# A change to a kernel

A Trainium2 kernel in raw Bass. Each change is traced through the code before it is run; then its result is given, and at the end why.

## The inputs

From the reference program:

~~~python
kernel_name = 'mk_flamingo_gated_d2_seqx_r8_927d6c'
~~~

The reference program's inputs, by name, type and shape:

~~~text
x: float32 [2, 512, 128]
ctx_1024: float32 [2, 154, 128]
g_xattn: float32 [2]
g_ffn: float32 [2]
L0_xattn_Wq: float32 [128, 1024]
L0_xattn_Wk: float32 [128, 1024]
L0_xattn_Wv: float32 [128, 1024]
L0_xattn_Wo: float32 [1024, 128]
L0_xattn_bo: float32 [128]
L0_xattn_q_gamma: float32 [64]
L0_xattn_q_beta: float32 [64]
L0_xattn_k_gamma: float32 [64]
L0_xattn_k_beta: float32 [64]
L0_ffn_w_router: float32 [8, 128]
L0_ffn_w_gate: float32 [256, 128]
L0_ffn_w_down: float32 [8, 128, 256]
L1_xattn_fm_w: float32 [8, 8]
L1_xattn_fm_b: float32 [8]
L1_xattn_fc_w: float32 [128, 256]
L1_xattn_fc_b: float32 [128]
L1_ffn_Wr: float32 [128, 8]
L1_ffn_br: float32 [8]
L1_ffn_W1: float32 [8, 128, 512]
L1_ffn_b1: float32 [8, 512]
L1_ffn_W2: float32 [8, 512, 128]
L1_ffn_b2: float32 [8, 128]
~~~

## The kernel

This version passes the check below. Parts that the changes do not touch are left out, as marked.

~~~python
from contextlib import ExitStack
import numpy as np
import concourse.bass as bass
from concourse import mybir
ALU = mybir.AluOpType
ACT = mybir.ActivationFunctionType
AX = mybir.AxisListType
F32 = mybir.dt.float32
F16 = mybir.dt.float16
BF16 = mybir.dt.bfloat16
U32 = mybir.dt.uint32
P = 128
B, N, D = 2, 512, 128
M = 154
KA, KC, KCP = 128, 26, 32
KW = KA + KCP
TB = N // P
T = B * TB
NH, HD = 16, 64
G = 4
NG = NH // G
GT = B * NG
EPS = 1e-5
# ... lines 24 to 26 left out
FD = 16
R1 = 32
NB = (N * B + E1 * (P - 1)) // P
WS = 64.0
ROWW = 2 * D + 1
ROW = {}
# ... lines 33 to 37 left out
ROWS = _at
def build(nc, x_d, out_d, rows_d, ident_d, tri_d, ctx_d, wq_d, wk_d, wv_d, wo_d, cols_d, fmq_d, unused_d,
          wgate_d, wdown_d, wrouter_d, fcw_d, wr_d, w1_d, b1_d, w2_d, b2_d):
    with ExitStack() as ctx:
        def sb(name, shape, dt=F32):
            return ctx.enter_context(nc.sbuf_tensor(name, shape, dt))
        def sem(name):
            return ctx.enter_context(nc.semaphore(name))
# ... lines 46 to 64 left out
        def row(name):
            a, b = ROW[name]
            return rows[:, a:b]
# ... lines 68 to 89 left out
        mx0 = sb("mx0", [P, 2, TB, R1], F16)
        mx0T = sb("mx0T", [P, 2, N // G], F16)
        ones16 = sb("ones16", [P, R1], F16)
        onesblk = sb("onesblk", [P, P], F16)
# ... lines 94 to 158 left out
        xs_d = nc.dram_tensor("sorted_tokens", (NB * P, ROWW), F32, kind="Internal").ap()
        ps = ctx.enter_context(nc.psum_tensor("ps", [P, 8, 512], F32))
# ... lines 161 to 238 left out
        s_proj = sem("projection_in_psum")
        s_sqr = sem("squares")
        s_ss = sem("square_sums")
        s_ry = sem("head_rsqrt")
        s_km = sem("keys_normalised")
        s_km2 = sem("keys_doubled")
        s_vh = sem("values_hi")
        s_vl = sem("values_lo")
        s_kt = sem("keys_transposed")
        s_kf = sem("keys_f32")
        s_kh = sem("keys_hi")
        s_kl = sem("keys_lo")
        s_qn = sem("queries_normalised")
        s_qh = sem("queries_hi")
        s_ql = sem("queries_lo")
        s_ones = sem("constant_columns")
        s_vz0 = sem("value_tables_set")
        s_mz = sem("maxima_table_zeroed")
        s_fin = sem("out_stored")
        s_qt = sem("queries_transposed")
        s_qea = sem("queries_out_act")
        s_qed = sem("queries_out_dve")
        s_s1 = sem("scores_for_max")
        s_mx = sem("maxima")
        s_mt = sem("maxima_transposed")
        s_md = sem("maxima_in_stacks")
        s_s2 = sem("scores")
        s_e = sem("exps")
        s_eh = sem("exps_hi")
        s_el = sem("exps_lo")
        s_pv = sem("weighted_values")
        s_st = sem("sums_transposed")
        s_o0 = sem("heads_normalised")
        s_wo = sem("attention_projected")
        s_mv = sem("ln_statistics")
        s_bo = sem("bias_added")
        s_x = sem("residual_updated")
        JOBS = (("kv", 0), ("kv", 1), ("q", 0), ("q", 1), ("q", 2), ("q", 3), ("kv", 2), ("kv", 3),
                ("q", 4), ("q", 5), ("q", 6), ("q", 7))
        NJ = len(JOBS)
        KTJOB = (3, 4, 5, 6, 9, 10, 11, 12)
        PROJ = []
        for _n in range(NJ):
            kind, i = JOBS[_n]
            PROJ.append(("k" if kind == "kv" else "q", i))
            if _n and JOBS[_n - 1][0] == "kv":
                PROJ.append(("km", JOBS[_n - 1][1]))
            if kind == "kv":
                PROJ.append(("v", i))
        def tail_values(part, b, j):
            lo = R1 * j
            return vcb0[lo:lo + KC, part, NG * b:NG * b + NG, :, lo:lo + R1]
        def tail_of(pv, j):
            return pv.rearrange("p (g j) (a d) -> p g j a d", j=G, a=2)[R1 * j:R1 * j + KC, :, j]
        def job_of(what, i):
            return JOBS.index(("q" if what == "q" else "kv", i))
        def pair(n):
            b = 2 * (n % 3)
            return ps[:, b:b + 2, :]
        def pair_of(what, i):
            return pair(PROJ.index((what, i)))
        q_stack = qs.rearrange("p t h a d -> p t h (a d)")
        def busy(pe, bank, n):
            for _ in range(n):
                pe.matmul(ps[:, bank, :], ident16[:], ident16[:].unsqueeze(1).to_broadcast([P, N // P, P]), start=True, stop=True)
        def groups():
            return range(-2, GT + 1)
        def where(g, j):
            return G * g + j, g // NG, G * (g % NG) + j
        def q_bank(g, half):
            return 4 if g == 0 and half else 5
        SLOTS = (0, 1, 2, G, 3)
        SL = len(SLOTS)
        def s_bank(n):
            return 2 + n % 2
        def attention_pe(pe):
            def scores_for_max(g, j):
                i, b, h = where(g, j)
                if j == 0:
                    pe.wait_ge(s_qed, g + 1)
                if j == 2:
                    pe.wait_ge(s_qea, g + 1)
                for half in range(2):
                    if i:
                        pe.wait_ge(s_mx, 2 * (i - 1) + half + 1)
                    for u in range(2):
                        t = 2 * half + u
                        last = pe.matmul(ps[:, half, u * M:u * M + M], qT[:, g % 3, j, t * P:t * P + P],
                                         kT[:, 0, b, h, 0:M], start=True, stop=True)
                    last.then_inc(s_s1, 1)
            def scores(g, n):
                slot = SLOTS[n]
                n += SL * g
                if slot == 0:
                    pe.wait_ge(s_md, 64 * (g + 1))
                if n >= 2:
                    pe.wait_ge(s_eh, n - 1)
                for w in range(2):
                    if slot < G:
                        i, b, h = where(g, slot)
                        last = pe.matmul(ps[:, s_bank(n), :], kT[:, w, b, h, 0:KA], qT[:, g % 3, slot, :],
                                         start=(w == 0), stop=(w == 1))
                    else:
                        for j in range(G):
                            i, b, h = where(g, j)
                            last = pe.matmul(ps[KCP * j:KCP * j + KCP, s_bank(n), :], kT[:, w, b, h, KA:KW],
                                             qT[:, g % 3, j, :], start=(w == 0), stop=(w == 1),
                                             tile_position=(0, KCP * j))
                last.then_inc(s_s2, 1)
            def queries_in(g, half):
                if g % NG == 0 and half == 0:
                    pe.wait_ge(s_ql, TB * (g // NG + 1))
                    pe.wait_ge(s_kl, NG * (g // NG + 1))
                if g and half:
                    pe.wait_ge(s_qed, g + 1)
                elif g:
                    pe.wait_ge(s_qea, g)
                o = ps[:, q_bank(g, half), :].bitcast(F16)
                for u in range(2):
                    h = G * (g % NG) + 2 * half + u
                    for t in range(TB):
                        last = pe.transpose(o[:, u * N + t * P:u * N + t * P + P],
                                            q_stack[:, TB * (g // NG) + t, h, :], ident16[:])
                last.then_inc(s_qt, 1)
            def summed(g):
                pe.wait_ge(s_el, SL * (g + 1))
                if g:
                    pe.wait_ge(s_st, g)
                for part, e in enumerate((eh, el)):
                    for j in range(G):
                        pe.matmul(ps[R1 * j:R1 * j + R1, 4, :], ones16[:], e[:, g % 2, j, :], start=(part == 0), stop=False,
                                  tile_position=(0, R1 * j))
                for part, e in enumerate((eh, el)):
                    last = pe.matmul(ps[:, 4, :], onesblk[:], e[:, g % 2, G, :], start=False, stop=(part == 1))
                last.then_inc(s_pv, 1)
            def times_values(g, half):
                b = g // NG
                if g:
                    pe.wait_ge(s_o0, 2 * (g - 1) + half + 1)
                for n, (e, v) in enumerate(((eh, 0), (eh, 1), (el, 0))):
                    for j in range(G):
                        h = G * (g % NG) + j
                        pe.matmul(ps[R1 * j:R1 * j + R1, 6 + half, :], va[:, v, b, h, R1 * half:R1 * half + R1],
                                  e[:, g % 2, j, :], start=(n == 0), stop=False, tile_position=(0, R1 * j))
                for n, (e, v) in enumerate(((eh, 0), (eh, 1), (el, 0))):
                    last = pe.matmul(ps[:, 6 + half, :], vcb0[:, v, g, half, :], e[:, g % 2, G, :],
                                     start=False, stop=(n == 2))
                last.then_inc(s_pv, 1)
            def projected(t, out, groups):
                for g in groups:
                    for half in range(2):
                        last = pe.matmul(out, o0[:, g, half, (t % TB) * P:(t % TB + 1) * P],
                                         wo[:, (2 * (g % NG) + half) * P:(2 * (g % NG) + half + 1) * P],
                                         start=(g % NG == 0 and half == 0), stop=(g % NG == NG - 1 and half == 1))
                return last
            for it in groups():
                ahead, now, behind = 0 <= it + 1 < GT, 0 <= it < GT, 0 <= it - 1 < GT
                if it == 0:
                    pe.wait_ge(s_qn, 2 * T)
                    pe.wait_ge(s_mt, 1)
                    busy(pe, 2, 8)
                if now:
                    scores(it, 0)
                if ahead:
                    scores_for_max(it + 1, 1)
                if now:
                    scores(it, 1)
                if ahead:
                    scores_for_max(it + 1, 2)
                if now:
                    scores(it, 2)
                if ahead:
                    scores_for_max(it + 1, 3)
                if behind:
                    summed(it - 1)
                    times_values(it - 1, 0)
                if now:
                    scores(it, 3)
                if it + 2 < GT:
                    queries_in(it + 2, 0)
                if behind:
                    times_values(it - 1, 1)
                if now:
                    scores(it, 4)
                if it + 2 < GT:
                    scores_for_max(it + 2, 0)
                    queries_in(it + 2, 1)
                if it in (GT - 2, GT - 1):
                    pe.wait_ge(s_qea, GT)
                    pe.wait_ge(s_qed, GT)
                    pe.wait_ge(s_o0, 2 * NG)
                    pe.wait_ge(dma["wo"], 16)
                    for t in range(2 * (it - GT + 2), 2 * (it - GT + 2) + 2):
                        projected(t, ps[:, 5, t * P:t * P + P], range(NG)).then_inc(s_wo, 1)
            pe.wait_ge(s_mx, 2 * G * GT)
            pe.wait_ge(s_eh, SL * GT)
            pe.wait_ge(s_o0, 2 * GT - 2)
            for t in range(TB, T):
                projected(t, ps[:, t - TB, 0:D], range(NG, GT - 1))
            pe.wait_ge(s_o0, 2 * GT)
            for t in range(TB, T):
                projected(t, ps[:, t - TB, 0:D], (GT - 1,)).then_inc(s_wo, 1)
        def queries_out(eng, g, half):
            o = ps[:, q_bank(g, half), :].bitcast(F16).rearrange("p (u n) -> p u n", u=2)
            dst = qT[:, g % 3, 2 * half:2 * half + 2, :]
            eng.wait_ge(s_qt, 2 * g + half + 1)
            if half == 1:
                eng.activation(dst, o, ACT.Copy).then_inc(s_qea, 1)
            else:
                eng.tensor_copy(dst, o).then_inc(s_qed, 1)
        def maxima_to_stacks(sp, g):
            sp.wait_ge(s_mt, g + 1)
            for q in range(P // R1):
                sp.dma_start(qT[P - 1:P, g % 3, :, :].rearrange("p j (t q n) -> p (j t) q n", t=TB, q=P // R1)[:, :, q, :],
                             mx0T[R1 * q:R1 * q + G, g % 2, :].rearrange("p (t n) -> p t n", n=R1)).then_inc(s_md, 16)
        def attention_act(act):
            for it in groups():
                if it == 0:
                    act.wait_ge(s_kl, GT)
                for n in range(SL):
                    if not 0 <= it < GT:
                        continue
                    slot, i = SLOTS[n], SL * it + n
                    act.wait_ge(s_s2, i + 1)
                    if it:
                        act.wait_ge(s_el, i - SL + 1)
                    act.activation(e32[:, slot, :], ps[:, s_bank(i), :], ACT.Exp).then_inc(s_e, 1)
                    if it >= 2:
                        act.wait_ge(s_pv, 3 * (it - 1))
                    act.activation(eh[:, it % 2, slot, :], ps[:, s_bank(i), :], ACT.Exp).then_inc(s_eh, 1)
                if it + 2 < GT:
                    queries_out(act, it + 2, 1)
        def attention_pool(pool, beside):
            for g in range(GT):
                for n, slot in enumerate(SLOTS):
                    pool.wait_ge(s_eh, SL * g + n + 1)
                    if g >= 2:
                        pool.wait_ge(s_pv, 3 * (g - 1))
                    pool.tensor_tensor(el[:, g % 2, slot, :], e32[:, slot, :], eh[:, g % 2, slot, :],
                                       ALU.subtract).then_inc(s_el, 1)
                beside(g)
        def attention_dve(dve, link, midway):
            def maxima(g, heads):
                for j in heads:
                    i = G * g + j
                    if j == 0 and g >= 2:
                        dve.wait_ge(s_mt, g - 1)
                    for half in range(2):
                        dve.wait_ge(s_s1, 2 * i + half + 1)
                        dve.tensor_reduce(mx0[:, g % 2, 2 * half:2 * half + 2, j],
                                          ps[:, half, 0:2 * M].rearrange("p (u m) -> p u m", u=2),
                                          AX.X, ALU.max).then_inc(s_mx, 1)
            def maxima_transposed(g):
                dve.wait_ge(s_mx, 2 * G * (g + 1))
                if g >= 2:
                    dve.wait_ge(s_md, 64 * (g - 1))
                dve.transpose(mx0T[:, g % 2, :], mx0[:, g % 2].rearrange("p t r -> p (t r)")).then_inc(s_mt, 1)
            def weighted(g):
                dve.wait_ge(s_pv, 3 * g + 1)
                if g:
                    dve.wait_ge(s_o0, 2 * g)
                dve.transpose(s0T.rearrange("p i r -> p (i r)"), ps[:, 4, :]).then_inc(s_st, 1)
                dve.wait_ge(s_st, g + 1)
                link(dve.reciprocal(rs0[:], s0T[:, :, 0]))
                link(dve.transpose(s0R, rs0[:].unsqueeze(2).to_broadcast([P, N // R1, R1])))
                for half in range(2):
                    if half and g + 3 < GT:
                        queries_out(dve, g + 3, 0)
                    dve.wait_ge(s_pv, 3 * g + half + 2)
                    dve.tensor_tensor(o0[:, g, half, :], ps[:, 6 + half, :], s0R, ALU.mult).then_inc(s_o0, 1)
            dve.wait_ge(s_mz, 1)
            for it in groups():
                if 0 <= it + 1 < GT:
                    maxima(it + 1, range(1, G))
                    maxima_transposed(it + 1)
                if 0 <= it - 1 < GT:
                    weighted(it - 1)
                if it + 2 < GT:
                    if it < 1:
                        queries_out(dve, it + 2, 0)
                    maxima(it + 2, (0,))
                if it == GT - 1:
                    midway()
        def z_bank(g):
            return 5 if g == 1 else 4
        def max_bank(n, u):
            return u if n in (0, 2, 4, 6) else 6 + u
        def max_bank_read(n, u):
            return 2 * (n - (2 if n < 2 * TB else 1)) + u + 1
        def query_features(pe, g):
            if g == 0:
                pe.wait_ge(s_xf, 5)
                pe.wait_ge(dma["fcw"], 16)
            if g == NG:
                pe.wait_ge(s_xf, 6)
            if g == 2:
                pe.wait_ge(s_fq, 1)
            if g >= 3:
                pe.wait_ge(s_ebc, g - 2)
            pe.matmul(ps[:, z_bank(g), :], fmq[:, g % NG].rearrange("p j r -> p (j r)"),
                      xnT[:, N * (g // NG):N * (g // NG) + N], start=True, stop=True).then_inc(s_zq, 1)
        def features_pe(pe):
            def scores_for_max(g, t):
                if t == 0:
                    pe.wait_ge(s_fq, g + 1)
                    if g == 0:
                        pe.wait_ge(s_yw, 2 * T - 2)
                for u in range(2):
                    if g or t >= 2:
                        pe.wait_ge(s_mxb, max_bank_read(TB * g + t, u))
                    lo, hi = 2 * R1 * u, 2 * R1 * u + 2 * R1
                    pe.matmul(ps[:, max_bank(TB * g + t, u), 0:2 * M], qT1[lo:hi, g, t * P:t * P + P], kb[lo:hi, g, 2 * u:2 * u + 2, 0:M],
                              start=True, stop=True, tile_position=(lo, 0)).then_inc(s_s1b, 1)
            def scores(g):
                pe.wait_ge(s_mdb[g % 2], 64 * (g // 2 + 1))
                if g == 0:
                    pe.wait_ge(s_mxb, 2 * 6 + 2)
                    pe.wait_ge(s_yw, 2 * T)
                for j in range(G):
                    if g:
                        pe.wait_ge(s_eb, G * (g - 1) + j + 1)
                    lo, hi = R1 * j, R1 * j + R1
                    pe.matmul(ps[:, j, :], kb[lo:hi, g, j, 0:KA], qT1[lo:hi, g, :], start=True, stop=True,
                              tile_position=(lo, 0)).then_inc(s_sb, 1)
            def scores_c(g):
                pe.wait_ge(s_kc, 1)
                if g:
                    pe.wait_ge(s_ebc, g)
                if g == GT - 2:
                    pe.wait_ge(s_x, 3)
                pe.matmul(ps[:, 4, :], kc[:, g, :], qT1[:, g, :], start=True, stop=True).then_inc(s_sbc, 1)
            def times_values(g):
                b, h = g // NG, G * (g % NG)
                if g == 0:
                    pe.wait_ge(s_fv, 10)
                    pe.wait_ge(s_vz, 5)
                    pe.wait_ge(s_xf, 6)
                else:
                    pe.wait_ge(s_ut, g)
                for j in range(G):
                    pe.wait_ge(s_eb, G * g + j + 1)
                    pe.matmul(ps[R1 * j:R1 * j + R1, 5, :], va1[:, b, h + j, :], e1[g % 2][:, j, :], start=True, stop=False,
                              tile_position=(0, R1 * j))
            def times_tail_values(g):
                pe.wait_ge(s_ebc, g + 1)
                pe.matmul(ps[:, 5, :], vcb[:, g // NG, g % NG, :], e1[g % 2][:, G, :], start=False, stop=True)\
                    .then_inc(s_u1, 1)
            def projected(t, out, groups):
                for g in groups:
                    last = pe.matmul(out, o1[:, g, (t % TB) * P:(t % TB + 1) * P], fcw[:, g % NG],
                                     start=(g % NG == 0), stop=(g % NG == NG - 1))
                return last
            query_features(pe, 1)
            for t in range(TB):
                scores_for_max(0, t)
            query_features(pe, 2)
            pe.wait_ge(s_yw, 2 * T)
            for t in range(TB):
                scores_for_max(1, t)
                busy(pe, 2, 1)
            for it in range(GT + 1):
                now, ahead = it < GT, it + 2 < GT
                if now:
                    scores(it)
                if ahead:
                    scores_for_max(it + 2, 0)
                if now:
                    scores_c(it)
                if ahead:
                    scores_for_max(it + 2, 1)
                if it:
                    times_values(it - 1)
                if ahead:
                    scores_for_max(it + 2, 2)
                if it:
                    times_tail_values(it - 1)
                if ahead:
                    scores_for_max(it + 2, 3)
                if it == 0:
                    ln_pe(pe, 2, 1)
# ... lines 619 to 632 left out
        def maxima_to_rows(sp, g):
            sp.wait_ge(s_mtb, g + 1)
            for q in range(P // R1):
                sp.dma_start(qT1[0:P:R1, g, :].rearrange("p (t q n) -> p t q n", t=TB, q=P // R1)[:, :, q, :],
                             mxT[R1 * q:R1 * q + G, g % 2, :].rearrange("p (t n) -> p t n", t=TB)).then_inc(s_mdb[g % 2], 16)
        def features_act(act, beside, first, late):
            def query_features(g):
                act.wait_ge(s_zq, g + 1)
                act.activation(qT1[:, g, :], ps[:, z_bank(g), :], ACT.Exp, bias=fbias[:, 0:1],
                               scale=cols[:, 0:1]).then_inc(s_fq, 1)
# ... lines 643 to 676 left out
            def weighted(g):
                dve.wait_ge(s_u1, g + 1)
                dve.transpose(u1.rearrange("p i r -> p (i r)"), ps[:, 5, :]).then_inc(s_ut, 1)
                dve.wait_ge(s_ut, g + 1)
                link(dve.reciprocal(rs1[:], u1[:, :, FD]))
                link(dve.tensor_tensor(u2[:, :, 0:FD], u1[:, :, 0:FD], rs1[:].unsqueeze(2).to_broadcast([P, N // R1, FD]),
                                       ALU.mult))
                dve.transpose(o1[:, g, :], u2.rearrange("p i r -> p (i r)")).then_inc(s_o1, 1)
# ... lines 685 to 694 left out
        def ln_count(k, u):
            return 2 * k + u if k else 1
        def ln_tiles(k, u):
            return range(TB * u, TB * u + TB) if k else range(T)
        def ln_bank(k, u):
            return 5 if (k, u) == (2, 1) else 6 + u
        def ln_pe(pe, k, u):
            for t in ln_tiles(k, u):
                pe.wait_ge(s_xn, T * k + t + 1)
                pe.transpose(ps[:, ln_bank(k, t // TB), (t % 4) * P:(t % 4 + 1) * P], pay[:, t, 0:D] if k == 3 else xn[:, t, :],
                             ident[:]).then_inc(s_xt, 1)
        def halves(ap):
            return (ap[:, 0:N], ap[:, N:2 * N])
        def ln_act(act, k, u):
            act.wait_ge(s_xt, T * k + TB * (u + 1))
            act.activation(halves(xnT if k else xnT0)[u], ps[:, ln_bank(k, u), :], ACT.Copy).then_inc(s_xf, 1)
            if k == 1:
                act.activation(halves(xh[:, 0, :])[u], ps[:, 6 + u, :], ACT.Copy).then_inc(s_xhi, 1)
        def ln_dve(dve, u):
            dve.wait_ge(s_xhi, u + 1)
            dve.tensor_tensor(halves(xh[:, 1, :])[u], ps[:, 6 + u, :], halves(xh[:, 0, :])[u],
                              ALU.subtract).then_inc(s_xlo, 1)
        def router_pe(pe, k, u):
            pe.wait_ge(dma["small"], 5 * 16)
            pe.wait_ge(s_xf, 4 * k + 2 + u + 1)
            for t in ln_tiles(1, u):
                last = pe.matmul(ps[:, 5, t * 8:t * 8 + 8], xnT[:, t * P:t * P + P], wrt[:, k, :], start=True, stop=True)
            if u:
                last.then_inc(s_rt, 1)
        LG, EX, GA, MA, MB, KM, CO, TM = range(8)
        def wide(ap):
            return ap.unsqueeze(2).to_broadcast([P, T, 8])
        def iota():
            return rows[:, ROW["iota"][0]:ROW["iota"][1]].unsqueeze(1).to_broadcast([P, T, 8])
# ... lines 729 to 746 left out
                def chosen(out):
                    return dve.scalar_tensor_tensor(out=out, in0=iota(), scalar=-8.0, in1=wide(g1[:, 3, :]), op0=ALU.add,
                                                    op1=ALU.is_equal)
# ... lines 750 to 768 left out
        def gates_act(act, k):
            act.wait_ge(s_gm, k + 1)
            act.activation(gt[:, EX], gt[:, LG], ACT.Exp).then_inc(s_ge, 1)
# ... lines 772 to 811 left out
        def heads(ap):
            return ap.rearrange("p (h d) -> p h d", d=HD)
        def bc(ap, shape, axis):
            return ap.unsqueeze(axis).to_broadcast(shape)
        @block.vector
        def _(dve):
            links = [0]
            reciprocals = [0]
            def link(ins, to=None):
                if to is not None:
                    reciprocals[0] += 1
                    ins.then_inc(to, 1)
                    dve.wait_ge(to, reciprocals[0])
                    return
                links[0] += 1
                ins.then_inc(s_dve, 1)
                dve.wait_ge(s_dve, links[0])
            def rsqrt_newton(y, v, t):
                link(dve.tensor_tensor(t, y, y, ALU.mult))
                link(dve.scalar_tensor_tensor(out=t, in0=t, scalar=-0.5, in1=v, op0=ALU.mult, op1=ALU.mult))
                return dve.scalar_tensor_tensor(out=y, in0=t, scalar=1.5, in1=y, op0=ALU.add, op1=ALU.mult)
            def residual(k, u):
                dve.wait_ge(s_wo, T * k + TB * (u + 1))
                dve.wait_ge(s_bo, 2 * k + 2)
                xs = x[:, TB * u:TB * u + TB, :]
                added = ps[:, 0:TB, 0:D] if u else ps[:, 5 - k, :].rearrange("p (t d) -> p t d", t=TB)
                dve.scalar_tensor_tensor(out=xs, in0=added,
                                         scalar=th[:, k:k + 1], in1=xs, op0=ALU.mult, op1=ALU.add).then_inc(s_x, 1)
                dve.wait_ge(s_x, 2 * k + u + 1)
                statistics_of(range(TB * u, TB * u + TB))
            def statistics_of(tiles):
                for t in tiles:
                    i = dve.bn_stats(st[:, t, :], x[:, t, :])
                link(i)
                for t in tiles:
                    i = dve.bn_aggr(mv[:, t, :], st[:, t, :])
                i.then_inc(s_mv, 1)
            def ln_variance(k, u):
                a, c = ln_tiles(k, u)[0], ln_tiles(k, u)[-1] + 1
                dve.wait_ge(s_mv, ln_count(k, u))
                dve.tensor_scalar(lnv[:, 0, a:c], mv[:, a:c, 1], 1.0, EPS, ALU.mult, ALU.add).then_inc(s_lv, 1)
            def ln_scale(k, u):
                a, c = ln_tiles(k, u)[0], ln_tiles(k, u)[-1] + 1
                dve.wait_ge(s_ly, ln_count(k, u))
                link(rsqrt_newton(lnv[:, 1, a:c], lnv[:, 0, a:c], lnv[:, 2, a:c]))
                for t in ln_tiles(k, u):
                    dve.tensor_scalar(pay[:, t, 0:D] if k == 3 else xn[:, t, :], x[:, t, :], mv[:, t, 0:1], lnv[:, 1, t:t + 1],
                                      ALU.subtract, ALU.mult).then_inc(s_xn, 1)
            def minus_means(w, i):
                link(dve.tensor_reduce(hmean[:, i, :], heads(w), AX.X, ALU.add, negate=True))
                return dve.tensor_scalar(hmean[:, i, :], hmean[:, i, :], 1.0 / HD, None, ALU.mult)
# ... lines 863 to 868 left out
            L = HD - 1
# ... lines 870 to 887 left out
            def counted(ins):
                links[0] += 1
                ins.then_inc(s_dve, 1)
                return links[0]
            def statistics(n):
                now, behind = n < NJ, 0 <= n - 1 < NJ
                if now:
                    kind, i = JOBS[n]
# ... lines 896 to 899 left out
                def summed(half):
                    dve.wait_ge(s_sqr, 2 * n + half + 1)
                    hs = slice(half * NH // 2, (half + 1) * NH // 2)
                    return dve.tensor_reduce(dst[:, hs], heads(sq[:, n % 2, :])[:, hs, :], AX.X, ALU.add)
# ... lines 904 to 918 left out
                    dve.wait_ge(s_dve, scaled)
                    link(dve.scalar_tensor_tensor(out=y, in0=t, scalar=1.5, in1=y, op0=ALU.add, op1=ALU.mult))
            def normalised(n):
                kind, i = JOBS[n]
                if kind == "kv":
                    if i == 2:
                        dve.wait_ge(s_kt, NG)
                    for half in range(2):
                        hs = slice(half * NH // 2, (half + 1) * NH // 2)
                        dve.wait_ge(s_proj, 2 * PROJ.index(("km", i)) + half + 1)
                        dve.tensor_tensor(km[:, i % 2, hs, 0, :], heads(pair_of("km", i)[:, half, :]),
                                          bc(ssk[:, 1, i, hs], [P, NH // 2, HD], 2), ALU.mult).then_inc(s_km, 1)
                else:
                    if i >= 2:
                        dve.wait_ge(s_qh, i - 1)
                        dve.wait_ge(s_ql, i - 1)
                    for half in range(2):
                        hs = slice(half * NH // 2, (half + 1) * NH // 2)
                        dve.tensor_tensor(qn[:, i % 2, hs, :], heads(pair_of("q", i)[:, half, :]),
                                          bc(ssq[:, 1, i, hs], [P, NH // 2, HD], 2), ALU.mult).then_inc(s_qn, 1)
            for n in range(NJ + 2):
                statistics(n)
                if n == 0:
                    dve.wait_ge(dma["wq"], 16)
                    minus_means(wq, 1).then_inc(s_wc, 1)
                if 0 <= n - 1 < NJ:
                    normalised(n - 1)
                if n < NJ and JOBS[n][0] == "kv":
                    c = JOBS[n][1]
                    dve.wait_ge(s_vh, c + 1)
                    pv = pair_of("v", c).rearrange("p a (h d) -> p (a h) d", d=HD)
                    if c % 2:
                        for j in range(G):
                            last = dve.tensor_tensor(tail_values(1, c // 2, j), tail_of(pv, j), tail_values(0, c // 2, j),
                                                     ALU.subtract)
                    else:
                        last = dve.tensor_tensor(va[:, 1, c // 2], pv, va[:, 0, c // 2], ALU.subtract)
                    last.then_inc(s_vl, 1)
                if n == 0:
                    ln_variance(0, 0)
                    ln_scale(0, 0)
            attention_dve(dve, link, lambda: residual(0, 0))
            ln_variance(1, 0)
            ln_scale(1, 0)
            residual(0, 1)
            ln_variance(1, 1)
            ln_dve(dve, 0)
            ln_scale(1, 1)
            ln_dve(dve, 1)
            def hidden_lo(u):
                for c in range(2):
                    dve.wait_ge(s_h0, 2 * u + c + 1)
                    dve.tensor_tensor(hh0[:, c, 1, u * N:u * N + N], hs[:, c, u * N:u * N + N],
                                      hh0[:, c, 0, u * N:u * N + N], ALU.subtract).then_inc(s_l0, 1)
# ... lines 973 to 983 left out
            def after(count):
                dve.wait_ge(s_dve, count)
# ... lines 986 to 1044 left out
            def midway():
                residual(1, 0)
                ln_variance(3, 0)
# ... lines 1048 to 1055 left out
            NBL, FIRST, BASE, END = range(4)
            def w8(ap, axis):
                return ap.unsqueeze(axis).to_broadcast([P, 8, 8])
            link(dve.tensor_tensor(e88[:], w8(total, 2), w8(row("k128"), 1), ALU.is_gt))
            link(dve.tensor_reduce(e8[:, NBL], e88[:], AX.X, ALU.add))
            link(dve.tensor_tensor(e88[:], w8(e8[:, NBL], 1), row("before").rearrange("p (a b) -> p a b", a=8), ALU.mult))
# ... lines 1062 to 1082 left out
            def tokens_lo(q):
                b0, b1 = 4 * q, min(4 * q + 4, NB)
                dve.wait_ge(s_bh, q + 1)
                dve.tensor_tensor(xsT[:, 1, b0 * P:b1 * P], ps[:, 6 + q % 2, 0:(b1 - b0) * P], xsT[:, 0, b0 * P:b1 * P],
                                  ALU.subtract).then_inc(s_bl, 1)
# ... lines 1088 to 1110 left out
        def _(pool):
# ... lines 1112 to 1114 left out
            def cast(dst, src):
                return pool.tensor_scalar(dst, src, 1.0, 0.0, ALU.mult, ALU.add)
# ... lines 1117 to 1143 left out
            pool.memset(km[:, :, :, 1, HD - 1:HD], 0.0).then_inc(s_ones, 1)
            for n in range(NJ + 2):
                if 0 <= n - 1 < NJ and JOBS[n - 1][0] == "kv":
                    c = JOBS[n - 1][1]
                    pool.wait_ge(s_km, 2 * (c + 1))
                    if c == 2:
                        pool.wait_ge(s_kt, NG)
                    cast(km[:, c % 2, :, 1, 0:HD - 1], km[:, c % 2, :, 0, 0:HD - 1]).then_inc(s_km2, 1)
                if 0 <= n - 2 < NJ and JOBS[n - 2][0] == "q":
                    t = JOBS[n - 2][1]
                    pool.wait_ge(s_qh, t + 1)
# ... lines 1155 to 1158 left out
                if n in KTJOB:
                    g = KTJOB.index(n)
                    pool.wait_ge(s_kf, g + 1)
                    b, h = g // NG, G * (g % NG)
                    pool.wait_ge(s_kh, g + 1)
# ... lines 1164 to 1167 left out
            def beside0(g):
                if g == 3:
                    pool.wait_ge(s_tanh, 1)
                    pool.wait_ge(s_xn, T)
                    pool.tensor_scalar(obo[:, 0, :], row("bo"), th[:, 0:1], 0.0, ALU.mult, ALU.add).then_inc(s_bo, 1)
                    pool.wait_ge(s_bo, 1)
                    pool.tensor_tensor(x[:], x[:], obo[:, 0, :].unsqueeze(1).to_broadcast([P, T, D]),
                                       ALU.add).then_inc(s_bo, 1)
            attention_pool(pool, beside0)
            links = [0]
            def link(ins):
                links[0] += 1
                ins.then_inc(s_pool, 1)
                pool.wait_ge(s_pool, links[0])
# ... lines 1182 to 1207 left out
            def weights_lo(e):
                pool.wait_ge(s_wh, e + 1)
                for v in range(2):
                    pool.tensor_tensor(w1s[:, e, 1, 512 * v:512 * v + 512], w1f[:, e % 2, v, :],
                                       w1s[:, e, 0, 512 * v:512 * v + 512], ALU.subtract).then_inc(s_wl, 1)
# ... lines 1213 to 1220 left out
            def scattered(b):
                pool.wait_ge(s_ye, b + 1)
                if b % 4 == 0:
                    pool.wait_ge(s_ii, b // 4 + 1)
                pool.indirect_dma_start(out=out_d, out_offset=bass.IndirectOffsetOnAxis(
                    ap=ids_i[:, b:b + 1], axis=0), in_=ys_rows[:, b, :], in_offset=None, bounds_check=B * N - 1, oob_is_err=False)\
                    .then_inc(s_fin, 16)
            for b in range(NB):
                scattered(b)
        @block.scalar
        def _(act):
            links = [0]
            def link(ins):
                links[0] += 1
                ins.then_inc(s_act, 1)
                act.wait_ge(s_act, links[0])
            def rsqrt_first(y, v):
                link(act.activation(y, v, ACT.Ln))
                return act.activation(y, y, ACT.Exp, scale=-0.5)
            def inverse(k, u):
                a, c = ln_tiles(k, u)[0], ln_tiles(k, u)[-1] + 1
                act.wait_ge(s_lv, ln_count(k, u))
                rsqrt_first(lnv[:, 1, a:c], lnv[:, 0, a:c]).then_inc(s_ly, 1)
# ... lines 1244 to 1246 left out
            act.preload_act_table_set("natural_log_exp_and_others")
            for n in range(NJ + 2):
                if n < NJ:
                    kind, i = JOBS[n]
                    what = "k" if kind == "kv" else "q"
                    if n >= 2:
                        act.wait_ge(s_ss, n - 1)
                    for half in range(2):
                        act.wait_ge(s_proj, 2 * PROJ.index((what, i)) + half + 1)
                        act.activation(sq[:, n % 2, half * 512:half * 512 + 512], pair_of(what, i)[:, half, :],
                                       ACT.Square).then_inc(s_sqr, 1)
                if 0 <= n - 1 < NJ:
                    kind, i = JOBS[n - 1]
                    act.wait_ge(s_ss, n)
                    st_ = ssk if kind == "kv" else ssq
                    rsqrt_first(st_[:, 1, i, :], st_[:, 0, i, :]).then_inc(s_ry, 1)
                if n < NJ and JOBS[n][0] == "kv":
                    c = JOBS[n][1]
                    act.wait_ge(s_proj, 2 * (PROJ.index(("v", c)) + 1))
# ... lines 1266 to 1275 left out
                if n == 1:
                    ln_act(act, 0, 0)
                    ln_act(act, 0, 1)
                if 0 <= n - 2 < NJ and JOBS[n - 2][0] == "q":
                    t = JOBS[n - 2][1]
                    act.wait_ge(s_qn, 2 * (t + 1))
                    act.activation(qs[:, t, :, 0, 0:HD - 1], qn[:, t % 2, :, 0:HD - 1], ACT.Copy).then_inc(s_qh, 1)
                if n in KTJOB:
# ... lines 1284 to 1288 left out
                    act.activation(kf[:, g % 2, :, :].rearrange("p (a h) k -> p a (h k)", a=2),
                                   ps[:, 6:8, 0:2 * KW], ACT.Identity, bias=coc[:]).then_inc(s_kf, 1)
                    act.wait_ge(s_kf, g + 1)
                    b, h = g // NG, G * (g % NG)
                    act.activation(kT[:, 0, b, h:h + G, :], kf[:, g % 2, :, :], ACT.Copy).then_inc(s_kh, 1)
# ... lines 1294 to 1310 left out
            def key_features(r):
                i0, i1 = 3 * r, min(3 * r + 3, GT)
                act.wait_ge(s_zk, r + 1)
                for j in range(G):
                    lo, hi = R1 * j, R1 * j + R1
                    act.activation(kb[lo:hi, i0:i1, j, 0:M],
                                   ps[lo:hi, 6 + r % 2, 0:(i1 - i0) * M].rearrange("p (i m) -> p i m", m=M), ACT.Exp,
                                   bias=fbias[lo:hi, 1:2], scale=cols[lo:hi, 0:1]).then_inc(s_fk, 1)
# ... lines 1319 to 1333 left out
            def weights_hi(e):
                act.wait_ge(dma_e[e % 2], 32 * (e // 2 + 1))
                act.activation(w1s[:, e, 0, :], w1f[:, e % 2].rearrange("p v n -> p (v n)"), ACT.Copy).then_inc(s_wh, 1)
# ... lines 1337 to 1342 left out
            def tokens_hi(q):
                b0, b1 = 4 * q, min(4 * q + 4, NB)
                act.wait_ge(s_bt, q + 1)
                act.activation(xsT[:, 0, b0 * P:b1 * P], ps[:, 6 + q % 2, 0:(b1 - b0) * P], ACT.Copy).then_inc(s_bh, 1)
# ... lines 1347 to 1363 left out
        def _(pe):
# ... lines 1365 to 1367 left out
            def project(n, x, w):
                for half in range(2):
                    banks_free(n - 3, half)
                    pe.matmul(pair(n)[:, half, :], x, w[:, half * 512:half * 512 + 512], start=True, stop=True)\
                        .then_inc(s_proj, 1)
            def keys_transposed(g):
                b, h0 = g // NG, G * (g % NG)
                if g == 0:
                    pe.wait_ge(s_ones, 3)
                    pe.wait_ge(s_xf, 2)
                else:
                    pe.wait_ge(s_kf, g)
                pe.wait_ge(s_km2, 2 * b + 2)
                for j in range(G):
                    for c, (w, at) in enumerate(((KA, 0), (KCP, KA))):
                        o = (j % 2) * KW + at
                        last = pe.transpose(ps[:, 6 + j // 2, o:o + w],
                                            km[0:w, c, h0 + j].rearrange("p a d -> p (a d)"), ident[0:w, 0:w])
                last.then_inc(s_kt, 1)
            def banks_free(n, half):
                if n < 0:
                    return
                what, i = PROJ[n]
                if what == "k":
                    pe.wait_ge(s_sqr, 2 * job_of(what, i) + half + 1)
                elif what == "km":
                    pe.wait_ge(s_km, 2 * i + half + 1)
                elif what == "v":
                    pe.wait_ge(s_vl, i + 1)
                else:
                    pe.wait_ge(s_qn, 2 * i + half + 1)
            pe.wait_ge(dma["ctx"], 16)
            for n, (what, i) in enumerate(PROJ):
                if n == 0:
                    pe.wait_ge(s_wc, 1)
                if (what, i) == ("km", 0):
                    pe.wait_ge(s_wkm, 3)
                if (what, i) == ("v", 0):
                    pe.wait_ge(dma["wv"], 16)
                if (what, i) == ("q", 0):
                    pe.wait_ge(s_xf, 1)
                    pe.wait_ge(s_wc, 3)
                if (what, i) == ("q", TB):
                    pe.wait_ge(s_xf, 2)
                if what == "q":
                    project(n, xnT0[:, i * P:i * P + P], wq)
                else:
                    project(n, ctxT[:, i, :], {"k": wk, "km": wkm, "v": wv}[what])
                if (what, i) == ("v", 1):
                    pe.wait_ge(s_coc, 1)
                    ln_pe(pe, 0, 0)
                if what in "qv" and job_of(what, i) in KTJOB:
                    keys_transposed(KTJOB.index(job_of(what, i)))
            keys_transposed(GT - 1)
            pe.wait_ge(s_qn, 2 * T - 2)
            pe.wait_ge(s_kf, GT)
            pe.wait_ge(s_ones, 2)
            pe.wait_ge(s_vz0, 3 + G)
            pe.wait_ge(s_cst, 2)
            attention_pe(pe)
            HILO = ((0, 0), (0, 1), (1, 0))
            ln_pe(pe, 1, 0)
            pe.wait_ge(dma["fmq"], 16)
            for c in range(2 * B):
                last = pe.matmul(ps[:, 4, c * P:(c + 1) * P], ctx2[:, c * P:(c + 1) * P],
                                 fmq.rearrange("p g j r -> p (g j) r")[:, :, FD:FD + 8], start=True, stop=True)
            last.then_inc(s_zv, 1)
            router_pe(pe, 0, 0)
            pe.wait_ge(s_mv, ln_count(1, 1))
            busy(pe, 7, 3)
            ln_pe(pe, 1, 1)
            pe.wait_ge(s_x, 2)
            pe.wait_ge(s_wg, 1)
            for u in range(2):
                pe.wait_ge(s_xlo, u + 1)
                for c in range(2):
                    for i, (w, a) in enumerate(HILO):
                        last = pe.matmul(ps[:, 2 * u + c, :], wgs[:, w, c * P:(c + 1) * P],
                                         xh[:, a, u * 512:u * 512 + 512], start=(i == 0), stop=(i == 2))
                    last.then_inc(s_hp, 1)
                if u == 0:
                    router_pe(pe, 0, 1)
            def positions():
                pe.wait_ge(s_mk, 1)
                for t in range(T):
                    for u in range(t + 1):
                        last = pe.matmul(ps[:, 5, t * 8:t * 8 + 8], trib[:] if u == t else onesb[:], maskb[:, u, :],
                                         start=(u == 0), stop=(u == t))
                last.then_inc(s_cum, 1)
            def key_features(r):
                if r == 2:
                    pe.wait_ge(s_fk, G)
                for n, i in enumerate(range(3 * r, min(3 * r + 3, GT))):
                    last = pe.matmul(ps[:, 6 + r % 2, n * M:n * M + M], fmq[:, i % NG].rearrange("p j r -> p (j r)"),
                                     ctx2[:, 2 * P * (i // NG):2 * P * (i // NG) + M], start=True, stop=True)
                last.then_inc(s_zk, 1)
# ... lines 1464 to 1492 left out
            ln_pe(pe, 3, 0)
            busy(pe, 7, 2)
            router_pe(pe, 1, 0)
            pe.wait_ge(s_mv, ln_count(3, 1))
            busy(pe, 7, 2)
            pe.wait_ge(s_ly, ln_count(3, 1))
            busy(pe, 7, 2)
            ln_pe(pe, 3, 1)
            busy(pe, 4, 2)
            router_pe(pe, 1, 1)
            busy(pe, 4, 3)
            pe.wait_ge(s_gm, 2)
            busy(pe, 4, 4)
            pe.wait_ge(s_mk, 2)
            for t in range(T):
# ... lines 1508 to 1515 left out
            def block_in(q):
                pe.wait_ge(s_xl[q], 16)
                if q >= 2:
                    pe.wait_ge(s_bl, q - 1)
                for b in range(4 * q, min(4 * q + 4, NB)):
                    last = pe.transpose(ps[:, 6 + q % 2, (b % 4) * P:(b % 4 + 1) * P], xs_rows[:, b, 0:D], ident[:])
                last.then_inc(s_bt, 1)
            def block_hidden(b):
                if b >= 2:
                    pe.wait_ge(s_h1, HC1 * (b - 1))
                for c in range(HC1):
                    for i, (v, a) in enumerate(HILO):
                        w = w1s[:, bass.ds(expert[b], 1), v, c * P:(c + 1) * P].rearrange("p a n -> p (a n)")
                        last = pe.matmul(ps[:, b % 2, c * P:(c + 1) * P], w, xsT[:, a, b * P:(b + 1) * P],
                                         start=(i == 0), stop=(i == 2))
                last.then_inc(s_h1p, 1)
            def block_output(b):
# ... lines 1533 to 1536 left out
                pe.matmul(ps[:, 2 + b % 2, 0:2 * D], oh8[:, b:b + 1].to_broadcast([E1, P]),
                          b2hl[:].rearrange("e v n -> e (v n)"), start=True, stop=False)
                for c in range(HC1):
                    w = w1s[:, bass.ds(expert[b], 1), :, 512 + c * P:512 + (c + 1) * P].rearrange("p a v n -> p (a v) n")
                    for a in ((0, 1) if c == 0 else (1, 0)):
                        last = pe.matmul(y[:, 0:2 - a, :], hT[:, b % 4, a, c * P:(c + 1) * P], w[:, 0:2 - a, :],
                                         start=False, stop=(c == HC1 - 1 and a == 0))
                last.then_inc(s_y1, 1)
            pe.wait_ge(s_sc[0], 16 * TB)
            busy(pe, 0, 9)
            pe.wait_ge(s_sc[1], 16 * TB)
            busy(pe, 0, 6)
            pe.wait_ge(s_wl, 2 * E1)
            pe.wait_ge(s_oh, 1)
# ... lines 1551 to 1562 left out
NAMES = ("rows", "ident", "tri", "ctx", "wq", "wk", "wv", "wo", "cols", "fmq", "unused", "wgate", "wdown", "wrouter",
         "fcw", "wr", "w1", "b1", "w2", "b2")
def laid_out(i):
    f = {k: np.asarray(v) for k, v in i.items()}
    row = np.zeros((1, ROWS), np.float32)
    for name, v in (("bo", f["L0_xattn_bo"]), ("gq", f["L0_xattn_q_gamma"]), ("bq", f["L0_xattn_q_beta"]),
                    ("gk", f["L0_xattn_k_gamma"]), ("bk", f["L0_xattn_k_beta"]), ("gx", f["g_xattn"]),
                    ("gf", f["g_ffn"]), ("fmb", np.tile(f["L1_xattn_fm_b"], NH)), ("fcb", f["L1_xattn_fc_b"]),
# ... lines 1571 to 1590 left out
    cols[:, FD:R1, 1] = np.tile(f["L1_xattn_fm_b"], 2)
# ... lines 1592 to 1603 left out
def kernel(**inputs):
    from concourse import bacc
    from concourse.bass_utils import run_bass_kernel_spmd
    nc = bacc.Bacc("TRN2", target_bir_lowering=False, num_devices=1)
    arrays = {k: np.ascontiguousarray(v) for k, v in laid_out(inputs).items()}
    aps = {k: nc.dram_tensor(k + "_in", v.shape, mybir.dt.from_np(v.dtype), kind="ExternalInput").ap()
           for k, v in arrays.items()}
    out = nc.dram_tensor("out", (B * N, D), F32, kind="ExternalOutput").ap()
    build(nc, aps["x"], out, *[aps[k] for k in NAMES])
    r = run_bass_kernel_spmd(nc, [{k + "_in": v for k, v in arrays.items()}], core_ids=[0])
    return r.results[0]["out"].reshape(B, N, D)
~~~

## The check

Each version is built for the chip and then run in the instruction-level simulator with its race detector on. The run must end, and the outputs must be finite and agree with the reference within bounds. A version can fail by a data race, a semaphore race, a deadlock, NaN or inf, wrong values, a read of memory that it has not written, or a refusal by the build. The simulator fills memory that was never written with NaN and refuses most reads of bytes that still belong to an earlier tile. The race detector takes semaphore waits and drains, with what follows from them, as order. Queue order serves between TensorE's matmuls and transposes, except in the row-tile case below; on another engine it does not order a compute instruction's write after an earlier compute instruction's read, whatever the distance. It also counts as data races, when nothing orders them, two engines on one PSUM bank and 32-partition quadrant, reads included; two matmuls from different row tiles of one tiling mode into one bank and quadrant; and two Pool instructions in which different Q7 cores both read or both write the same 16 partitions, the cores being counted from each operand's start partition. A wait on an engine's compute instruction covers its earlier compute instructions. Most reads of SBUF or PSUM bytes last written under another tensor's name are refused, padding included.

## Change 1, to the kernel above

~~~diff
--- before.py
+++ after.py
@@ -375,6 +375,8 @@
                 b = g // NG
                 if g:
                     pe.wait_ge(s_o0, 2 * (g - 1) + half + 1)
+                elif half == 0:
+                    pe.wait_ge(s_kf, GT)
                 for n, (e, v) in enumerate(((eh, 0), (eh, 1), (el, 0))):
                     for j in range(G):
                         h = G * (g % NG) + j
@@ -394,9 +396,8 @@
             for it in groups():
                 ahead, now, behind = 0 <= it + 1 < GT, 0 <= it < GT, 0 <= it - 1 < GT
                 if it == 0:
+                    ahead = False
                     pe.wait_ge(s_qn, 2 * T)
-                    pe.wait_ge(s_mt, 1)
-                    busy(pe, 2, 8)
                 if now:
                     scores(it, 0)
                 if ahead:
@@ -420,9 +421,16 @@
                     times_values(it - 1, 1)
                 if now:
                     scores(it, 4)
-                if it + 2 < GT:
+                if it == -2:
+                    queries_in(0, 1)
+                    pe.wait_ge(s_qn, 2 * T - 2)
+                    scores_for_max(0, 0)
+                elif it + 2 < GT:
                     scores_for_max(it + 2, 0)
                     queries_in(it + 2, 1)
+                if it == -1:
+                    for j in range(1, G):
+                        scores_for_max(1, j)
                 if it in (GT - 2, GT - 1):
                     pe.wait_ge(s_qea, GT)
                     pe.wait_ge(s_qed, GT)
@@ -514,7 +522,7 @@
                 if 0 <= it - 1 < GT:
                     weighted(it - 1)
                 if it + 2 < GT:
-                    if it < 1:
+                    if -2 < it < 1:
                         queries_out(dve, it + 2, 0)
                     maxima(it + 2, (0,))
                 if it == GT - 1:
@@ -941,6 +949,8 @@
                 if n == 0:
                     dve.wait_ge(dma["wq"], 16)
                     minus_means(wq, 1).then_inc(s_wc, 1)
+                if n - 1 == NJ - 1:
+                    queries_out(dve, 0, 0)
                 if 0 <= n - 1 < NJ:
                     normalised(n - 1)
                 if n < NJ and JOBS[n][0] == "kv":
@@ -1419,8 +1429,7 @@
                 if what in "qv" and job_of(what, i) in KTJOB:
                     keys_transposed(KTJOB.index(job_of(what, i)))
             keys_transposed(GT - 1)
-            pe.wait_ge(s_qn, 2 * T - 2)
-            pe.wait_ge(s_kf, GT)
+            pe.wait_ge(s_qn, 2 * T - 4)
             pe.wait_ge(s_ones, 2)
             pe.wait_ge(s_vz0, 3 + G)
             pe.wait_ge(s_cst, 2)
~~~

### Trace

1. The hunks, in the diff's order.
 - `times_values`: adds `pe.wait_ge(s_kf, GT)` at g=0, half 0. It guards PSUM banks 6 and 7.
 - `attention_pe`, it==0: sets `ahead = False`, drops `pe.wait_ge(s_mt, 1)` and `busy(pe, 2, 8)` (bank 2).
 - The tail of the trip: at it=-2, `queries_in(0, 1)` (bank 4) moves before `scores_for_max(0, 0)` (banks 0, 1) with a wait of 14 on s_qn. At it=-1, `scores_for_max(1, j)` for j=1..3 is added (qT slot 1, s_s1, s_mx).
 - `attention_dve`: `queries_out(dve, 0, 0)` no longer runs at it=-2.
 - DVE projection loop: at n=12 `queries_out(dve, 0, 0)` runs before `normalised(11)` (bank 5, qT slot 0, s_qt, s_qed).
 - PE before attention: the wait on s_qn falls from 14 to 12; the wait on s_kf is removed.

2. Lowered s_qn wait. Constants: T=8, TB=4, GT=8, NG=4, NJ=12. PROJ positions are q4 15, km3 16, q5 17, q6 18, q7 19. With `b = 2 * (n % 3)`, q5 holds banks 4 and 5, q6 banks 0 and 1, q7 banks 2 and 3. Each query tile adds 2 to s_qn, so 12 means q0 to q5 are normalised. `queries_in(0, 0)` writes `q_bank(0,0)` = 5 and `queries_in(0, 1)` bank 4, both freed by q5. ACT's squares of q5 precede through s_ss and s_ry. `scores_for_max(0, 0)` writes banks 0 and 1 only after the new wait of 14, which covers q6. Bank 2 is first written by `scores(0, 0)`, after `pe.wait_ge(s_qn, 2 * T)`. These hold.

3. Does the moved `queries_out(dve, 0, 0)` deadlock? DVE at n=12 waits for s_qt 1. PE's `queries_in(0, 0)` needs s_ql 4 (q3, Pool n=7), s_kl 4 (Pool n=6), s_qn 12 (DVE n=10), and `keys_transposed(7)` before it, which needs s_kf 7 (ACT n=11). Project q7 needs s_km 8, from DVE n=8. None waits for `normalised(11)`. ACT at n=13 waits for s_qn 16, which follows the copy. The producers of s_cst and s_vz0 are in omitted lines; nothing printed puts them behind q7. No cycle appears in the printed lines.

4. Removed s_kf wait. Banks 6 and 7 receive key transposes, and ACT reads them before incrementing s_kf. The first attention write there is `times_values(0, 0)` at it=1, where the new `elif half == 0` waits for 8; half 1 follows on the PE queue. The kT tables read by groups 0 to 3 are covered by s_kl 4, and groups 4 on by s_kl 8 in `queries_in(4, 0)`. Closed.

5. Bank 5 reuse at `queries_in(1, 0)`: it waits for s_qea 1, but bank 5's earlier contents, (0,0), were read by DVE. `scores_for_max(0, 0)` waits for s_qed 1 earlier on the PE queue, so the read is finished. Bank 4's (0,1) is read by ACT, and `scores_for_max(0, 2)` waits for s_qea 1 long before `summed(0)`.

6. The new scores_for_max(1, 1..3) at it=-1.
 - j=1 waits for s_mx 9, given by DVE's `maxima(1, (0,))` at the end of its it=-1.
 - j=2 waits for s_qea 2, given by ACT's `queries_out(act, 1, 1)` after s_qt 4; PE has already issued `queries_in(1, 1)`.
 - j=3 waits for s_mx 13 and 14, from `maxima(1, range(1, G))` at DVE it=0.
 All progress. At it=0 `ahead = False` stops them being issued twice, so s_s1 counts stay 2 per head.

7. What did the old place of those scores order? Before the change, PE at it=0 ran `scores(0, 0)` first, with `pe.wait_ge(s_md, 64 * (g + 1))`, that is 64, and only then `scores_for_max(1, 1)`. So the maxima of group 1, s_mt=2 and the second group of DMAs all came after s_md had reached 64. The same pattern holds at later trips: `scores(it, 0)` waits for 64(it+1) before `scores_for_max(it + 1, 1)`.

 Now group 1's scores are issued at it=-1, with no wait on s_md. DVE at it=0 runs `maxima(1, range(1, G))`, then `maxima_transposed(1)`: it waits for s_mx 16, and its s_md wait is only `if g >= 2`. It increments s_mt to 2.

8. Can SP then issue group 1's DMAs with group 0's still in flight? `maxima_to_stacks` waits only `sp.wait_ge(s_mt, g + 1)` and issues four DMAs, each `.then_inc(s_md, 16)`. For g=0 these are four, total 64; for g=1 four more on the same semaphore. The calling line is not printed, and the function itself waits for no s_md. Being one queue does not help: the Trainium skill says completion is not FIFO per issuing engine, and that two in-flight DMAs sharing a semaphore can fill each other's count. It asks for one semaphore per in-flight slot.

 PE's `pe.wait_ge(s_md, 64)` in `scores(0, 0)` can therefore be met by, say, 48 from group 0 plus 16 from group 1. Row 127 of qT slot 0 could then still lack one quarter of its maxima. The wait is one that different increments can meet, and nothing in the printed lines orders group 1's increments after it.

9. Is there an indirect order? The removed `pe.wait_ge(s_mt, 1)` gave none on s_md. ACT at it=-1 waits only on s_qt, DVE only on s_s1, s_mx and s_qt. The first s_md wait on DVE is at g=2, for 64, and comes after group 1's transpose; group 2's transpose needs `scores_for_max(2, 1)`, which PE reaches at it=1 after `scores(1, 0)` waits for 128. So the exposed waits are the 64 on PE and the 64 on DVE at g=2, the former first. Elsewhere the passing code keeps two semaphores, `s_mdb[g % 2]`, for the feature maxima, where groups do overlap.

10. Remaining places. mx0 and mx0T are indexed `g % 2`, so groups 0 and 1 do not overwrite each other. `queries_out` for g=1 and g=2 still runs under `-2 < it < 1`. Dropping `busy` loses only bank 2 filler writes.

11. Weighing: banks, copies and progress close. The fault is the shared s_md with two groups of DMAs in flight; it is a property of the ordering, which a detector sees whatever the real timing. Its consequence, an unordered read of qT row 127, is a data race at the same point, but the semaphore count is what breaks first. The forecast is a semaphore race on s_md; an unseen wait in the SP caller is the one thing that could prevent it.

Verdict before the run: it fails with a semaphore race (chance of passing: 8 in 100).

### Result

The version failed with a semaphore race.

~~~text
SemaphoreRace: SP (I-78) increments semaphore 224:maxima_in_stacks from 64 to 80 and is not ordered after PE (I-2936)'s wait for it >= 64, which can be met by SP (I-73) (incremented it to 16), SP (I-74) (incremented it to 32), SP (I-75) (incremented it to 48), SP (I-76) (incremented it to 64) and also by SP (I-74) (incremented it to 32), SP (I-75) (incremented it to 48), SP (I-76) (incremented it to 64) and this update: on hardware the wait may pass after either.
~~~

## Trying a fix

Step 8 found this: SP (I-78) is a group 1 DMA raising s_md from 64 to 80, able to replace I-73 in PE (I-2936)'s wait for 64. Group g's DMAs need ordering after all earlier counts; one SP wait covers PE's and DVE's waits.

~~~diff
--- before.py
+++ after.py
@@ -457,4 +457,6 @@
         def maxima_to_stacks(sp, g):
             sp.wait_ge(s_mt, g + 1)
+            if g:
+                sp.wait_ge(s_md, 64 * g)
             for q in range(P // R1):
                 sp.dma_start(qT[P - 1:P, g % 3, :, :].rearrange("p j (t q n) -> p (j t) q n", t=TB, q=P // R1)[:, :, q, :],
~~~

Before group g is issued, all 64 * g earlier increments have arrived, so no new one can stand in for a counted one at PE or at DVE's g >= 2 wait. The earlier DMAs finish without needing later SP work, so no cycle arises, and the totals stay the same. The remaining risk is a fault hidden behind this one, such as an overlap of memory or a constant's wait in omitted lines; the printed banks and qT slots close. Chance of passing: 86 in 100.

The patched version passed the check.

The pass confirms that ordering each group's DMAs after all earlier ones on `s_md` closes the fault. The patch cures it: group 1's scores stay hoisted, and the wait holds back only the DMAs of `maxima_to_stacks` and whatever SP issues after them. It gives up the overlap of one group's DMAs with the next group's. Each hunk of the change was tested only together with the rest, and the patched version was not run on a chip.

## Why change 1 failed

The rule is in the message and also in the Trainium skill's DMA page: a wait for an earlier DMA's count is unsafe while that DMA and a later one on the same semaphore can be in flight together, since the later one's early completions can fill the count. Before the change, the wait in `scores(0, 0)` came ahead of `scores_for_max(1, 1)` on PE. On a chip PE might read row `P - 1` of `qT` slot 0 before all maxima land (not run).

The trace in hindsight. The forecast was right. Steps 7 and 8 decided it: group 1's scores moved ahead of the wait for 64, and `maxima_to_stacks` had no `s_md` wait of its own. Two clauses are false. Step 7 puts all the maxima of group 1 after the wait for 64; before the change those of its head 0, from `scores_for_max(1, 0)` at it = -1, were not held by it, and only heads 1 to 3 were, which still kept `s_mt` = 2 and the second group of DMAs behind the wait. Step 9 counts DVE's wait for 64 at g = 2 as exposed, but by that step's own account it follows PE's wait for 128, which needs all eight DMAs of groups 0 and 1. The result settles the doubt in step 11 about an unseen wait in the SP caller: none orders I-78 after PE's wait. Step 3 rested partly on omitted producers of `s_cst` and `s_vz0`; the patched version keeps that reordering and passes, so no deadlock lay there.

To carry over. When work is hoisted ahead of a semaphore wait, check whether that wait was what kept two groups of DMAs on one semaphore from being in flight together; if so, possible cures are to order the next group's DMAs after that wait by another path, to make the issuing engine wait for the earlier group's full count before it issues them, or to give each group in flight its own semaphore.
